# A change to a kernel

A Trainium2 kernel in raw Bass. Each change is traced through the code before it is run; then its result is given, and at the end why.

## The inputs

The reference program's inputs, by name, type and shape:

~~~text
x: float32 [64, 128, 128]
ctx_512: float32 [64, 120, 64]
L0_xattn_Wq: float32 [128, 128]
L0_xattn_Wkv: float32 [256, 64]
L0_xattn_Wo: float32 [128, 128]
L0_ffn_Wr: float32 [8, 128]
L0_ffn_br: float32 [8]
L0_ffn_W1: float32 [8, 512, 128]
L0_ffn_b1: float32 [8, 512]
L0_ffn_W2: float32 [8, 128, 512]
L0_ffn_b2: float32 [8, 128]
L1_xattn_ln1_g: float32 [128]
L1_xattn_ln1_b: float32 [128]
L1_xattn_ln2_g: float32 [128]
L1_xattn_ln2_b: float32 [128]
L1_xattn_a1_wq: float32 [16, 128, 32]
L1_xattn_a1_wk: float32 [16, 128, 32]
L1_xattn_a1_wv: float32 [16, 128, 32]
L1_xattn_a1_li1_w: float32 [512, 128]
L1_xattn_a1_li1_b: float32 [128]
L1_xattn_a1_lnx_g: float32 [128]
L1_xattn_a1_lnx_b: float32 [128]
L1_xattn_a1_lny_g: float32 [128]
L1_xattn_a1_lny_b: float32 [128]
L1_xattn_a1_ln3_g: float32 [128]
L1_xattn_a1_ln3_b: float32 [128]
L1_xattn_a1_li2_w: float32 [128, 512]
L1_xattn_a1_li2_b: float32 [512]
L1_xattn_a1_li3_w: float32 [512, 128]
L1_xattn_a1_li3_b: float32 [128]
L1_xattn_a2_wq: float32 [16, 128, 32]
L1_xattn_a2_wk: float32 [16, 64, 32]
L1_xattn_a2_wv: float32 [16, 64, 32]
L1_xattn_a2_li1_w: float32 [512, 128]
L1_xattn_a2_li1_b: float32 [128]
L1_xattn_a2_lnx_g: float32 [128]
L1_xattn_a2_lnx_b: float32 [128]
L1_xattn_a2_lny_g: float32 [64]
L1_xattn_a2_lny_b: float32 [64]
L1_xattn_a2_ln3_g: float32 [128]
L1_xattn_a2_ln3_b: float32 [128]
L1_xattn_a2_li2_w: float32 [128, 512]
L1_xattn_a2_li2_b: float32 [512]
L1_xattn_a2_li3_w: float32 [512, 128]
L1_xattn_a2_li3_b: float32 [128]
L1_ffn_router_w: float32 [128, 64]
L1_ffn_w1: float32 [64, 128, 128]
L1_ffn_w2: float32 [64, 64, 128]
~~~

## The kernel

This version passes the check below. Parts that the changes do not touch are left out, as marked.

~~~python
import concourse.bass as bass
from concourse import mybir
from contextlib import ExitStack
F32 = mybir.dt.float32
BF16 = mybir.dt.bfloat16
I32 = mybir.dt.int32
U32 = mybir.dt.uint32
ALU = mybir.AluOpType
ACT = mybir.ActivationFunctionType
AX = mybir.AxisListType
P = 128
TOK = 128
CTX = 120
LAT = 64
HEADS = 16
NG = 4
D0 = 8
D1 = 32
E0, FF0 = 8, 512
E1, TOPK, CAP, I1 = 64, 4, 128, 64
EPS = 1e-5
def positive(n):
    return not isinstance(n, int) or n > 0
class Unit:
    def __init__(self, base, i, per, r):
        self.base, self.i, self.per, self.r = base, i, per, r
# ... lines 27 to 30 left out
def build_program(nc, t, out, NB=64):
    NTOK = NB * TOK
    TILES0 = NB + E0
    PAD0 = NTOK
    SLOTS0 = E0 * NTOK + TILES0 * P
    SLOTS1 = E1 * CAP
    CROWS = TOPK * NTOK
# ... lines 38 to 41 left out
    list1_d = nc.dram_tensor("list1_d", (SLOTS1, 2), F32).ap()
    c_d = nc.dram_tensor("c_d", (CROWS, P), F32).ap()
    y127_d = nc.dram_tensor("y127_d", (E1, P), F32).ap()
    ctx = ExitStack()
    with ctx:
        def sb(name, shape, dt=F32):
            return ctx.enter_context(nc.sbuf_tensor(name, shape, dt))
        def sem(name):
            return ctx.enter_context(nc.semaphore(name))
        xres = sb("xres", [P, NB, P])
# ... lines 52 to 57 left out
        w1_1 = big[:, 0:8192].rearrange("p (e f) -> p e f", e=E1)
        w2_1 = big[:, 8192:12288].rearrange("p (e h) -> p e h", e=E1 // 2)
# ... lines 60 to 73 stand in the diff
        ltri = sb("ltri", [P, P], BF16)
        onesb = sb("onesb", [P, P], BF16)
        zeros = sb("zeros", [P, P])
        wqT0 = sb("wqT0", [P, P])
        wkvT0 = sb("wkvT0", [LAT, 2 * P])
        woT0 = sb("woT0", [P, P])
        wrT0 = sb("wrT0", [P, E0])
        br0 = sb("br0", [P, E0])
        rw1 = sb("rw1", [P, E1])
        wq, wk, wv, li1, li2, li3, bv = ([sb(f"{n}{a}", [P, 512]) for a in (1, 2)]
                                         for n in ("wq", "wk", "wv", "li1", "li2", "li3", "bv"))
        bq, bk, b2c = ([sb(f"{n}{a}", [P, 4]) for a in (1, 2)] for n in ("bq", "bk", "b2c"))
        li1b, li3b, g_ln, b_ln = ([sb(f"{n}{a}", [P, P]) for a in (1, 2)]
                                  for n in ("li1b", "li3b", "g_ln", "b_ln"))
        cols = sb("cols", [P, 2, 6])
        qT = sb("qT", [P, 2, 512])
        kT = sb("kT", [P, 512])
        kbd = sb("kbd", [P, NG, 512])
        vS = sb("vS", [P, 2, 512])
        nmax = sb("nmax", [P, 2, 4])
        prob = sb("prob", [P, 2, 512])
        pT = sb("pT", [P, 2, 512])
        pTm = sb("pTm", [P, 2, 512])
        den = sb("den", [P, 2, HEADS])
        rd = sb("rd", [P, HEADS])
        rdx = sb("rdx", [P, 512])
        rS = sb("rS", [P, 512])
        oT = sb("oT", [P, 2, 512])
        zS = sb("zS", [P, P])
        zT = sb("zT", [P, P])
# ... lines 104 to 107 left out
        xx = sb("xx", [P, P])
        shared = sb("shared", [P, 1024])
        xxb = shared[:, 0:512].rearrange("p (u d) -> p u d", d=P)
        hT = shared[:, 512:1024]
# ... lines 112 to 119 stand in the diff
        xnS = sb("xnS", [P, 2, P])
        xnT = sb("xnT", [P, P])
        st_h, st_x, st_c, st_3, st_n = (sb(n, [P, 10]) for n in
                                        ("st_h", "st_x", "st_c", "st_3", "st_n"))
        lg = sb("lg", [P, E1])
# ... lines 125 to 137 left out
        count1 = sb("count1", [P, E1])
        pos = sb("pos", [P, E1])
# ... lines 140 to 142 left out
        dest = sb("dest", [P, 2, 4], U32)
        pay = sb("pay", [P, 2, TOPK, 2])
# ... lines 145 to 160 left out
        nt_f = sb("nt_f", [1, E0])
        ends = sb("ends", [1, E0])
# ... lines 163 to 168 stand in the diff
        cb = [vS[:, 0, :], vS[:, 1, :], oT[:, 0, :], oT[:, 1, :]]
        poS = pT[:, 0, :].rearrange("p (b d) -> p b d", d=P)
        poT = pT[:, 1, :].rearrange("p (b d) -> p b d", d=P)
        csum2 = prob
# ... lines 173 to 179 stand in the diff
        s_const = sem("s_const")
# ... lines 181 to 184 left out
        s_made = sem("s_made")
        s_init = sem("s_init")
        s_c0 = sem("s_c0")
        s_prep = sem("s_prep")
        s_prep_pe = sem("s_prep_pe")
        s_q, s_k, s_v = sem("s_q"), sem("s_k"), sem("s_v")
        s_kd = [sem(f"s_kd{g}") for g in range(NG)]
# ... lines 192 to 195 left out
        s_pt = [sem("s_pt_even"), sem("s_pt_odd")]
        s_ptm = sem("s_ptm")
        s_pv = sem("s_pv")
        s_rd = sem("s_rd")
# ... lines 200 to 205 stand in the diff
        s_z, s_c = sem("s_z"), sem("s_c")
        s_ht = sem("s_ht")
        s_zT = sem("s_zT")
        s_qps, s_kps, s_vps = sem("s_qps"), sem("s_kps"), sem("s_vps")
# ... lines 210 to 213 left out
        s_xo = sem("s_xo")
        s_3var, s_3rstd = sem("s_3var"), sem("s_3rstd")
        s_z3, s_z3t, s_z3T = sem("s_z3"), sem("s_z3t"), sem("s_z3T")
        s_li2, s_gelu, s_li3 = sem("s_li2"), sem("s_gelu"), sem("s_li3")
        s_ss = sem("s_ss")
        s_sum = sem("s_sum")
        s_nvar, s_nrstd = sem("s_nvar"), sem("s_nrstd")
        s_xn, s_xnt, s_xnT = sem("s_xn"), sem("s_xnt"), sem("s_xnT")
        s_lgps = sem("s_lgps")
        s_lg = sem("s_lg")
        s_v8 = sem("s_v8")
# ... lines 225 to 228 left out
        s_cumr = sem("s_cumr")
        s_dest = sem("s_dest")
        s_xnd = [sem("s_xnd_even"), sem("s_xnd_odd")]
        s_sc = [sem("s_sc_even"), sem("s_sc_odd")]
        s_sc1 = [sem("s_sc1_even"), sem("s_sc1_odd")]
# ... lines 234 to 254 left out
        NINIT = -(-(SLOTS0 // P) // P) + 2
# ... lines 256 to 263 left out
            def n(self, each, k=0):
                return self.i * (self.per * each) + ((self.base + self.off) * each + k)
            def l(self, each, k=0):
                return self.i * (self.per * each) + (self.off * each + k)
            def b(self, each, k=0):
                return self.i * (2 * each) + (self.first * each + k)
            def gb(self, each, k=0):
                return self.i * (2 * each) + ((self.base + self.first) * each + k)
            def pair(self, each):
                return self.i * each + self.first // 2 * each
# ... lines 274 to 286 left out
        def pipeline_b(eng, half):
# ... lines 288 to 291 left out
            def fixed(p):
                def at(d):
                    q = p + d
                    if 2 <= q < 2 * NB - 2:
                        return seq(0, q + 2)
                    ends = {-2: (0, 0, 0), 0: (1, 1, 0), 2 * NB - 1: (2 * NB - 2, NB - 2, 1),
                            2 * NB + 1: (2 * NB - 1, NB - 1, 1)}
                    return Work(0, 4, *ends[q], NB) if q in ends else None
                return at
            for p in range(-6, 10):
                half(fixed(p))
# ... lines 303 to 309 stand in the diff
            for i in range(2):
# ... lines 311 to 325 left out
        def _(sp):
            x_v = t["x"].rearrange("b s d -> s b d")
# ... lines 328 to 333 stand in the diff
                              (rw1, "router")):
                sp.dma_start(dst[:, :], t[name]).then_inc(s_load0, 16)
            sp.dma_start(br0[:, :], t["br0"].partition_broadcast(P)).then_inc(s_load0, 16)
            def load_rest():
                sp.dma_start(xres[:, FIRST:NB, :], x_v[:, FIRST:NB, :]).then_inc(s_x[1], 16)
                sp.dma_start(ctx_sb[:, FIRST:NB, :], c_v[:, FIRST:NB, :]).then_inc(s_x[1], 16)
            def load_layer1():
                for a in range(2):
                    for n, dst in (("wq", wq), ("wk", wk), ("wv", wv), ("li1", li1), ("li2", li2),
                                   ("li3", li3), ("b2c", b2c)):
                        rows = LAT if (a == 1 and n in ("wk", "wv")) else P
                        sp.dma_start(dst[a][0:rows, :], t[f"{n}{a}"]).then_inc(s_load, 16)
                    for n, dst in (("li1b", li1b), ("li3b", li3b), ("g_ln", g_ln), ("b_ln", b_ln)):
                        sp.dma_start(dst[a][:, :], t[f"{n}{a}"].partition_broadcast(P)).then_inc(s_load, 16)
                    for k, n in enumerate(("lnxg", "lnxb", "lnyg", "lnyb", "ln3g", "ln3b")):
# ... lines 349 to 355 stand in the diff
                for at in range(0, rows, P):
                    n = min(P, rows - at)
                    sp.dma_start(list0_rows[at:at + n, :], padlist0[0:n, :]).then_inc(s_init, 16)
                list1_v = list1_d.rearrange("(p e) c -> p (e c)", e=E1)
                sp.dma_start(list1_v, padlist1[:, :].bitcast(F32)).then_inc(s_init, 16)
                sp.dma_start(xn0_d[NTOK:NTOK + P, :], zeros[:, :]).then_inc(s_init, 16)
# ... lines 362 to 411 left out
            def half_b(at):
                y, t3 = at(4), at(-3)
                if y and y.a == 0:
                    if positive(n := y.b(1, -1)):
                        sp.wait_ge(s_x2, n)
# ... lines 417 to 424 stand in the diff
            for s in range(2):
                sp.wait_ge(s_sc1[s], 64 * (NB // 2))
# ... lines 427 to 465 left out
        def _(pe):
# ... lines 467 to 483 left out
            def scores_ahead(u, h, g):
                if g < 2 and u:
                    scores(u, g + 2)
                if g >= 2 and h:
                    scores(h, g - 2)
            def transposes(u, g):
                T = u.T
                pe.wait_ge(s_exp, u.n(4, g + 1))
                if positive(n := u.n(2, g // 2)):
                    pe.wait_ge(s_pt[g % 2], n)
                for c in range(4):
                    last = tr(tbank[g % 2][0:T, c * P:(c + 1) * P],
                              prob[:, g % 2, c * T:(c + 1) * T], ident)
                last.then_inc(s_tr, 1)
# ... lines 498 to 519 left out
            def spread(u):
                pe.wait_ge(s_rd, u.n(1, 1))
                if positive(n := u.n(1, 0)):
                    pe.wait_ge(s_rs, n)
                for g in range(1 if u.base == 0 else 4):
                    w = slice(g * P, (g + 1) * P)
                    last = tr(dbank[:, w], rdx[:, w], ident)
                last.then_inc(s_r, 1)
            def router_transpose(v, b):
                pe.wait_ge(s_xn, v.gb(1, 1))
                tr(b[:, 0:P], xnS[:, v.bs, :], ident).then_inc(s_xnt, 1)
            def router_logits(v, b, w, n):
                pe.wait_ge(s_xnT, v.gb(1, 1))
                mm(b[:, 0:n], xnT[:, :], w[:, :], start=True, stop=True).then_inc(s_lgps, 1)
            def router_counts(v, b, n):
                pe.wait_ge(s_mask, v.gb(1, 1))
# ... lines 536 to 542 stand in the diff
                if h.base == 0:
                    pe.wait_ge(s_c, h.n(1, 1))
                elif h.a:
                    pe.wait_ge(s_c, h.gb(1, 1))
# ... lines 547 to 666 left out
            def project(h, b, w, x, T, done):
                for c in range(4):
# ... lines 669 to 751 stand in the diff
                pe.wait_ge(s_h, u.count(1, 1))
                pe.wait_ge(s_hT, u.count(1, -1))
                pe.nop(nofuse=True)
                tr(bank[4 + q][:, 0:P], glu[:, q, :], ident).then_inc(s_htr, 1)
# ... lines 756 to 804 left out
        def _(act):
# ... lines 806 to 816 left out
            def exps_ahead(u, h, g):
                if g < 2 and u:
                    exps(u, g + 2)
                if g >= 2 and h:
                    exps(h, g - 2)
            def pt_even(u, g):
                act.wait_ge(s_tr, u.n(4, g + 1))
                if positive(n := u.n(4, g - 1)):
                    act.wait_ge(s_pv, n)
                af(pT[0:u.T, 0, :], tbank[0][0:u.T, :], ACT.Copy).then_inc(s_pt[0], 1)
            def copy_spread(t, width):
                act.wait_ge(s_r, t.n(1, 1))
                if positive(n := t.n(1, 0)):
                    act.wait_ge(s_oT, n)
                af(rS[:, 0:width], dbank[:, 0:width], ACT.Copy).then_inc(s_rs, 1)
            def inputs_T(h):
                act.wait_ge(s_ht, h.n(1, 1))
                if h.base == 0 or h.a:
                    af(cT[:, :], m0[0:LAT, P:P + CTX], ACT.Copy)
                af(zT[:, :], m0[:, 0:P], ACT.Copy).then_inc(s_zT, 1)
            def copy_xnT(v, b):
                act.wait_ge(s_xnt, v.gb(1, 1))
                af(xnT[:, :], b[:, 0:P], ACT.Copy).then_inc(s_xnT, 1)
# ... lines 840 to 862 left out
            def relu(u, q):
                act.wait_ge(s_htr, u.count(1, 1))
                if positive(n := u.count(1, -1)):
                    act.wait_ge(s_yps, n)
# ... lines 867 to 908 stand in the diff
                act.wait_ge(s_h, u.count(1, -1))
                af(silu[:, q, 0:I1], bank[2 + q][:, 0:I1], ACT.Silu).then_inc(s_sil, 1)
            def last_slot(u, k, q):
                act.wait_ge(s_y, u.count(1, 1))
                af(ylast[96:128, k, :], bank[6 + q][96:128, 0:P], ACT.Copy).then_inc(s_yl, 1)
# ... lines 914 to 942 left out
        def _(pool):
            g_ = nc.gpsimd
            def rstd(st, rows=P, a=1.0, c=EPS):
                g_.tensor_scalar(st[0:rows, 8:9], st[0:rows, 7:8], a, c, ALU.mult, ALU.add)
                pool.drain()
                return g_.tensor_tensor(st[0:rows, 9:10], st[0:rows, 8:9], neghalf[0:rows, :], ALU.pow)
# ... lines 949 to 955 stand in the diff
                    pool.wait_ge(s_hvar, h2.n(1, 1))
                    pool.nop(nofuse=True)
                    rstd(st_h).then_inc(s_hrstd, 1)
                if t:
                    pool.wait_ge(s_nvar, t.n(1, 1))
# ... lines 961 to 980 left out
            def scatter(u, k, dst, idx):
                pool.wait_ge(s_y, u.count(1, 1))
                pool.nop(nofuse=True)
                g_.indirect_dma_start(out=dst, out_offset=bass.IndirectOffsetOnAxis(
                    ap=idx[:, k:k + 1].bitcast(U32), axis=0), in_=yS[:, k, :], in_offset=None,
                    bounds_check=dst.shape[0] - 1, oob_is_err=False)\
                    .then_inc(s_ysc[k], 16)
            def experts(n, base, src, dst, idx, ready):
# ... lines 989 to 994 left out
                def after(last):
                    for k in range(RING - LAG, RING):
                        scatter(Unit(base, last, RING, k), k, dst, idx)
# ... lines 998 to 1018 stand in the diff
                    if h2.a:
# ... lines 1020 to 1022 left out
                    if h2.a:
# ... lines 1024 to 1046 stand in the diff
                    rstd(st_x)
                    pool.drain()
                    pool.wait_ge(s_ht, h2.n(1, 0))
                    pool.nop(nofuse=True)
                    normalise(zS[:, :], xx[:, :], st_x).then_inc(s_z, 1)
                    if positive(n := h2.l(1, -3)):
                        pool.wait_ge(s_xo, n)
# ... lines 1054 to 1074 stand in the diff
            pool.wait_ge(s_c0, 16 * (CROWS // (4 * P)))
            def indices_there(u, k):
# ... lines 1077 to 1094 left out
        def _(dve):
            v_ = nc.vector
            def after():
                dve.drain()
            def copy(o, i):
                return v_.tensor_copy(o, i)
            def norm_stats(st, src, done, rows=P):
                v_.bn_stats(st[0:rows, 0:6], src)
                after()
                v_.bn_aggr(st[0:rows, 6:8], st[0:rows, 0:6]).then_inc(done, 1)
            def normalise(dst, src, st, rows=P):
                return v_.tensor_scalar(dst, src, st[0:rows, 6:7], st[0:rows, 9:10],
                                        ALU.subtract, ALU.mult)
# ... lines 1108 to 1115 left out
            def maxima_ahead(u, h, g):
                if g < 2 and u:
                    maxima(u, g + 2)
                if g >= 2 and h:
                    maxima(h, g - 2)
            def pt_odd(u, g):
                dve.wait_ge(s_tr, u.n(4, g + 1))
                if positive(n := u.n(4, g - 1)):
                    dve.wait_ge(s_pv, n)
                copy(pT[0:u.T, 1, :], tbank[1][0:u.T, :]).then_inc(s_pt[1], 1)
# ... lines 1126 to 1139 left out
            def finish_core(u, width):
                dve.wait_ge(s_rs, u.n(1, 1))
                dve.wait_ge(s_pv, u.n(4, 4))
                v_.tensor_tensor(oT[:, u.slot, 0:width], obank[:, 0:width], rS[:, 0:width],
                                 ALU.mult).then_inc(s_oT, 1)
            def bcast(col, n):
                return col.unsqueeze(2).to_broadcast([P, 4, n])
            v_.memset(zeros[:, :], 0.0).then_inc(s_made, 1)
            v_.memset(onesb[:, :], 1.0)
            v_.memset(count0[:, :], 0.0)
# ... lines 1150 to 1157 stand in the diff
            v_.tensor_scalar(wqT0[:, :], wqT0[:, :], float(D0) ** -0.5, None, ALU.mult)\
                .then_inc(s_made, 1)
            dve.wait_ge(s_x[0], 32)
            def project_a(h):
                s = h.slot
                dve.wait_ge(s_qps, h.n(1, 1))
# ... lines 1164 to 1262 left out
            v_.tensor_scalar(stile[:, :], etile[:, :], float(NTOK), None, ALU.mult)
            after()
# ... lines 1265 to 1270 stand in the diff
                if a:
                    after()
                copy(tmp[0:rk, :], cols[0:rk, a, 3:4].to_broadcast([rk, P])).then_inc(s_prep, 1)
# ... lines 1274 to 1340 left out
            def second_norm(h):
# ... lines 1342 to 1350 left out
                after()
                norm_stats(st_x, xx[:, :], s_xvar)
# ... lines 1353 to 1372 stand in the diff
                dve.nop(nofuse=True)
                v_.max(out=v8[:, :], in_=lg[:, :])
                after()
                v_.tensor_scalar(nv0[:, :], v8[:, 0:1], -1.0, None, ALU.mult).then_inc(s_v8, 1)
# ... lines 1377 to 1382 left out
                after()
                v_.tensor_reduce(mask_f[:, :], oh4[:, :, :].rearrange("p k e -> p e k"), AX.X, ALU.add)
# ... lines 1385 to 1402 stand in the diff
                v_.tensor_tensor(oh4s[:, :, :], oh4[:, :, :],
                                 posw[:, :].unsqueeze(1).to_broadcast([P, TOPK, E1]), ALU.mult)
# ... lines 1405 to 1408 left out
                v_.tensor_scalar(pay_i[:, s, :, 0], pay_i[:, s, :, 0], 2.0 * P, None, ALU.add)
# ... lines 1410 to 1458 stand in the diff
                    if positive(n := t.l(1, 0)):
                        dve.wait_ge(s_ss, n)
                    v_.tensor_tensor(xo[:, :], m0[:, 0:P], xxb[:, t.ring, :], ALU.add)\
# ... lines 1462 to 1478 stand in the diff
            after()
# ... lines 1480 to 1537 left out
                step_c(0, k)
# ... lines 1539 to 1560 stand in the diff
    for s in range(2):
# ... lines 1562 to 1565 left out
def layouts(np, a):
    c = np.ascontiguousarray
# ... lines 1568 to 1573 stand in the diff
    o["wrT0"] = c(a["L0_ffn_Wr"].T)
# ... lines 1575 to 1605 left out
    NB = a["x"].shape[0]
# ... lines 1607 to 1613 left out
~~~

## The check

Each version is built for the chip and then run in the instruction-level simulator with its race detector on. The run must end, and the outputs must be finite and agree with the reference within bounds. A version can fail by a data race, a semaphore race, a deadlock, NaN or inf, wrong values, a read of memory that it has not written, or a refusal by the build. The simulator fills memory that was never written with NaN and refuses most reads of bytes that still belong to an earlier tile. The race detector takes semaphore waits and drains, with what follows from them, as order. Queue order serves between TensorE's matmuls and transposes, except in the row-tile case below; on another engine it does not order a compute instruction's write after an earlier compute instruction's read, whatever the distance. It also counts as data races, when nothing orders them, two engines on one PSUM bank and 32-partition quadrant, reads included; two matmuls from different row tiles of one tiling mode into one bank and quadrant; and two Pool instructions in which different Q7 cores both read or both write the same 16 partitions, the cores being counted from each operand's start partition. A wait on an engine's compute instruction covers its earlier compute instructions. Most reads of SBUF or PSUM bytes last written under another tensor's name are refused, padding included.

## Change 1, to the kernel above

~~~diff
--- before.py
+++ after.py
@@ -60,14 +60,13 @@
         cst = sb("cst", [P, CST_WIDTH])
         cst_i = sb("cst_i", [P, CSTI_WIDTH], I32)
         ident = cst[:, 0:128]
-        ltri_f = cst[:, 128:256]
-        ones_h = cst[:, 256:384].rearrange("p (g c) -> p g c", g=NG)
-        ones32 = cst[:, 384:416]
-        iota64 = cst[:, 416:480]
-        slot0 = cst[:, 480:488]
-        kmask = cst[:, 488:492]
-        neghalf = cst[:, 493:494]
-        tilenum = cst[0:1, 494:494 + TILES0]
+        ones32 = cst[:, 128:160]
+        iota64 = cst[:, 160:224]
+        slot0 = cst[:, 224:232]
+        kmask = cst[:, 232:236]
+        neghalf = cst[:, 236:237]
+        tilenum = cst[0:1, 238:238 + TILES0]
+        pick = cst[:, 318:830].rearrange("p (c t) -> p c t", c=4)
         padlist0 = cst_i[:, 0:128]
         padlist1 = cst_i[:, 128:256]
         tokid = cst_i[:, 256:258]
@@ -112,8 +111,8 @@
         b2bc0 = shared[:, :].rearrange("p (e d) -> p e d", e=E0)
         xo = sb("xo", [P, P])
         ss = sb("ss", [P, P])
-        ssa = sb("ssa", [P, P])
-        ssb = sb("ssb", [P, P])
+        ssa = woT0
+        ssb = zeros
         xp = sb("xp", [P, 2, P])
         z3 = sb("z3", [P, P])
         z3T = sb("z3T", [P, P])
@@ -163,6 +162,12 @@
         etile, stile, btile = (rS[0:1, at:at + TILES0] for at in (0, P, 2 * P))
         etile_i = sb("etile_i", [1, TILES0], I32)
         base_i = sb("base_i", [1, TILES0], I32)
+        kT2 = pTm
+        pTb = kbd
+        pTmb = (prob, pT)
+        nm = padlist0.bitcast(F32)
+        nmT = padlist1.bitcast(F32)
+        lnden = rdx
         list1 = kbd[:, 0, 0:2 * (E1 + 4)].rearrange("p (e c) -> p e c", c=2)
         list1_i = list1.bitcast(I32)
         y127 = kbd[0:E1, 1, 0:P]
@@ -173,7 +178,9 @@
         acc = pTm[:, 0, :].rearrange("p (b d) -> p b d", d=P)
         acc2 = pTm[:, 1, :].rearrange("p (b d) -> p b d", d=P)
         outS = kT[:, :].rearrange("p (b d) -> p b d", d=P)
-        bank = [ctx.enter_context(nc.psum_tensor(f"bank{i}", [P, 512], F32)) for i in range(8)]
+        core = ctx.enter_context(nc.psum_tensor("core", [P, 4, 512], F32))
+        bank = [core[:, i, :] for i in range(4)]
+        bank += [ctx.enter_context(nc.psum_tensor(f"bank{i}", [P, 512], F32)) for i in range(4, 8)]
         sbank, tbank = bank[0:2], bank[2:4]
         obank, dbank = bank[4], bank[5]
         m0, m1 = bank[6], bank[7]
@@ -200,6 +207,10 @@
         s_r = sem("s_r")
         s_rs = sem("s_rs")
         s_oT = sem("s_oT")
+        s_score, s_nm, s_nmt, s_nmT = sem("s_score"), sem("s_nm"), sem("s_nmt"), sem("s_nmT")
+        s_scoreT, s_pexp, s_pmask = sem("s_scoreT"), sem("s_pexp"), sem("s_pmask")
+        s_den, s_ln, s_rden = sem("s_den"), sem("s_ln"), sem("s_rden")
+        s_val, s_oTb = sem("s_val"), sem("s_oTb")
         s_hvar, s_hrstd = sem("s_hvar"), sem("s_hrstd")
         s_xvar, s_xrstd = sem("s_xvar"), sem("s_xrstd")
         s_cvar, s_crstd = sem("s_cvar"), sem("s_crstd")
@@ -303,7 +314,7 @@
             with eng.Fori(3, NPAIR - 1) as i:
                 for r in range(4):
                     half(lambda d: seq(i, r + d))
-            for p in range(2 * NB - 6, 2 * NB + 7):
+            for p in range(2 * NB - 6, 2 * NB + 8):
                 half(fixed(p))
         def ring_rounds(eng, n, step, after):
             rounds = n // RING
@@ -328,6 +339,7 @@
             c_v = t["ctx"].rearrange("b s d -> s b d")
             sp.dma_start(cst[:, :], t["cst"]).then_inc(s_const, 16)
             sp.dma_start(cst_i[:, :], t["cst_i"]).then_inc(s_const, 16)
+            sp.dma_start(xx[:, :], t["ltri"]).then_inc(s_const, 16)
             sp.dma_start(xres[:, 0:FIRST, :], x_v[:, 0:FIRST, :]).then_inc(s_x[0], 16)
             sp.dma_start(ctx_sb[:, 0:FIRST, :], c_v[:, 0:FIRST, :]).then_inc(s_x[0], 16)
             for dst, name in ((wqT0, "wqT0"), (wkvT0, "wkvT0"), (woT0, "woT0"), (wrT0, "wrT0"),
@@ -349,7 +361,7 @@
                         rows = LAT if (a == 1 and n.startswith("lny")) else P
                         sp.dma_start(cols[0:rows, a, k:k + 1], t[f"{n}{a}"]).then_inc(s_load, 16)
             def start_lists():
-                sp.wait_ge(s_const, 32)
+                sp.wait_ge(s_const, 48)
                 sp.wait_ge(s_made, 2)
                 rows = SLOTS0 // P
                 list0_rows = list0_d.rearrange("(r q) o -> r (q o)", q=P)
@@ -417,8 +429,6 @@
                         sp.nop(nofuse=True)
                     sp.dma_start(yb[:, y.bs, :], y0_d[bass.ds(y.batch * P, P), :])\
                         .then_inc(s_y0[y.bs], 16)
-                if at(1):
-                    spread_keys(at(1))
                 if t3 and t3.a:
                     store_xn(t3, xn1_d)
             pipeline_b(sp, half_b)
@@ -536,7 +546,7 @@
                 mm(b[:, 0:n], ltri[:, :], mask_b[:, 0:n], start=True, stop=True)
                 mm(b[:, n:2 * n], onesb[:, :], mask_b[:, 0:n], start=True, stop=True)\
                     .then_inc(s_cum, 1)
-            pe.wait_ge(s_const, 32)
+            pe.wait_ge(s_const, 48)
             pe.wait_ge(s_load0, 16 * 6)
             pe.wait_ge(s_made, 4)
             def inputs_T(h):
@@ -669,83 +679,122 @@
                     last = mm(b[:, c * T:(c + 1) * T], w[:, c * P:(c + 1) * P], x,
                               start=True, stop=True)
                 last.then_inc(done, 1)
+            def score_rows(u):
+                s, T = u.slot, u.T
+                pe.wait_ge(s_q, u.n(1, 1))
+                pe.wait_ge(s_k, u.n(1, 1))
+                if positive(n := u.l(2, 0)):
+                    pe.wait_ge(s_pexp, n)
+                for c in range(4):
+                    for g in range(NG):
+                        r = slice(32 * g, 32 * g + 32)
+                        last = mm(core[:, g, c * T:(c + 1) * T], qT[r, s, c * P:(c + 1) * P],
+                                  kT2[r, s, c * T:(c + 1) * T], start=True, stop=True)
+                last.then_inc(s_score, 1)
+            def denominators(t):
+                pe.wait_ge(s_pexp, t.l(2, 2))
+                for g in range(NG):
+                    for c in range(4):
+                        last = mm(dbank[32 * c:32 * c + 32, g * P:(g + 1) * P],
+                                  ones32[0:t.T, :], pTb[0:t.T, g, c * P:(c + 1) * P],
+                                  start=True, stop=True)
+                last.then_inc(s_den, 1)
+            def values_b(t):
+                s, T = t.slot, t.T
+                pe.wait_ge(s_v, t.n(1, 1))
+                if t.a == 0:
+                    pe.wait_ge(s_pmask, t.b(2, 2))
+                for g in range(NG):
+                    w = pTb[:, g, :] if t.a else pTmb[g // 2][:, g % 2, :]
+                    for c in range(4):
+                        last = mm(obank[32 * c:32 * c + 32, g * P:(g + 1) * P],
+                                  vS[0:T, s, (4 * c + g) * 32:(4 * c + g + 1) * 32],
+                                  w[0:T, c * P:(c + 1) * P], start=True, stop=True)
+                last.then_inc(s_val, 1)
+            def score_columns(u):
+                s, T = u.slot, u.T
+                pe.wait_ge(s_nmT, u.l(1, 1))
+                for c in range(4):
+                    for g in range(NG):
+                        r = slice(32 * g, 32 * g + 32)
+                        mm(core[0:T, g, c * P:(c + 1) * P], kT2[r, s, c * T:(c + 1) * T],
+                           qT[r, s, c * P:(c + 1) * P], start=(c == 0), stop=False,
+                           skip_group_check=True)
+                    for g in range(NG):
+                        r = slice(32 * g, 32 * g + 32)
+                        last = mm(core[0:T, g, c * P:(c + 1) * P], pick[r, c, 0:T], nmT[r, :],
+                                  start=False, stop=(c == 3), skip_group_check=True)
+                last.then_inc(s_scoreT, 1)
             def half_b(at):
-                u, t, t2, t3, t4, h, h2 = at(0), at(-1), at(-2), at(-3), at(-4), at(1), at(2)
+                u, t, t2, t3, t4, t5, h, h2 = (at(0), at(-1), at(-2), at(-3), at(-4), at(-5),
+                                               at(1), at(2))
                 y = cT if h and h.a else zT
-                scores_ahead(u, h, 0)
                 if u:
-                    transposes(u, 0)
+                    score_rows(u)
+                if t:
+                    if u:
+                        pe.wait_ge(s_v, u.n(1, 1))
+                    denominators(t)
+                    values_b(t)
+                if t3:
+                    pe.wait_ge(s_gelu, t3.l(1, 1))
+                if t2:
+                    pe.wait_ge(s_z3, t2.l(1, 1))
+                    tr(m1[:, 0:P], z3[:, :], ident).then_inc(s_z3t, 1)
+                if t4 and t4.a:
+                    pe.wait_ge(s_xn, t4.gb(1, 1))
+                    tr(m1[:, P:2 * P], xnS[:, t4.bs, :], ident).then_inc(s_xnt, 1)
+                if t2:
+                    pe.wait_ge(s_z3T, t2.l(1, 1))
+                if t4 and t4.a:
+                    pe.wait_ge(s_xnT, t4.gb(1, 1))
+                if t3:
+                    for c in range(4):
+                        last = mm(m1[:, 0:P], hT[:, c * P:(c + 1) * P], li3[t3.a][:, c * P:(c + 1) * P],
+                                  start=(c == 0), stop=(c == 3))
+                    last.then_inc(s_li3, 1)
                 if h:
                     pe.wait_ge(s_zT, h.n(1, 1))
-                    project(h, m0, wq[h.a], zT[:, :], TOK, s_qps)
+                if u:
+                    pe.wait_ge(s_nm, u.l(1, 1))
+                    tr(m0[:, 0:P], nm[:, :], ident).then_inc(s_nmt, 1)
+                if h:
+                    if t:
+                        pe.wait_ge(s_ln, t.l(1, 1))
+                    project(h, dbank, wk[h.a][0:h.rk, :], y[:, :], h.T, s_kps)
+                if u:
+                    score_columns(u)
+                if h:
+                    if t:
+                        pe.wait_ge(s_oTb, t.l(1, 1))
+                    project(h, obank, wq[h.a], zT[:, :], TOK, s_qps)
                 if t2:
                     if t3:
                         pe.wait_ge(s_sum, t3.l(1, 1))
-                    pe.wait_ge(s_z3, t2.l(1, 1))
-                    tr(m1[:, 0:P], z3[:, :], ident).then_inc(s_z3t, 1)
-                if t:
-                    if t4 and t4.a:
-                        pe.wait_ge(s_lg, t4.gb(1, 1))
-                    spread(t)
-                    values(t, 3)
-                if h:
-                    pe.wait_ge(s_q, h.n(1, 1))
-                    project(h, m0, wk[h.a][0:h.rk, :], y[:, :], h.T, s_kps)
-                scores_ahead(u, h, 1)
-                if u:
-                    transposes(u, 1)
-                if t2:
-                    pe.wait_ge(s_z3T, t2.l(1, 1))
                     for c in range(4):
                         last = mm(m1[:, c * P:(c + 1) * P], li2[t2.a][:, c * P:(c + 1) * P],
                                   z3T[:, :], start=True, stop=True)
                     last.then_inc(s_li2, 1)
-                if h:
-                    pe.wait_ge(s_k, h.n(1, 1))
-                    mm(m0[0:h.T, :], y[:, :], wv[h.a][0:h.rk, :], start=True, stop=True)\
-                        .then_inc(s_vps, 1)
-                if u:
-                    values(u, 0)
-                scores_ahead(u, h, 2)
-                if u:
-                    transposes(u, 2)
                 if t:
-                    if h:
-                        pe.wait_ge(s_v, h.n(1, 1))
-                    pe.wait_ge(s_oT, t.n(1, 1))
+                    pe.wait_ge(s_oTb, t.l(1, 1))
                     for g in range(4):
                         last = mm(m0[:, 0:P], oT[:, t.slot, g * P:(g + 1) * P],
                                   li1[t.a][:, g * P:(g + 1) * P], start=(g == 0), stop=(g == 3))
                     last.then_inc(s_li1, 1)
-                if t and (t3 and t3.a or t4 and t4.a):
-                    pe.wait_ge(s_rs, t.n(1, 1))
-                if t3 and t3.a:
-                    router_transpose(t3, dbank)
+                if h:
+                    pe.wait_ge(s_k, h.n(1, 1))
+                    mm(dbank[0:h.T, :], y[:, :], wv[h.a][0:h.rk, :], start=True, stop=True)\
+                        .then_inc(s_vps, 1)
+                if t:
+                    pe.wait_ge(s_xo, t.l(1, 1))
                 if t4 and t4.a:
-                    router_counts(t4, dbank, E1)
-                if u:
-                    values(u, 1)
-                scores_ahead(u, h, 3)
-                if u:
-                    transposes(u, 3)
-                if t2:
-                    pe.wait_ge(s_gelu, t2.l(1, 1))
-                    for c in range(4):
-                        last = mm(m1[:, 0:P], hT[:, c * P:(c + 1) * P], li3[t2.a][:, c * P:(c + 1) * P],
-                                  start=(c == 0), stop=(c == 3))
-                    last.then_inc(s_li3, 1)
-                if t3 and t3.a:
-                    router_logits(t3, dbank, rw1, E1)
-                if u:
-                    values(u, 2)
+                    router_logits(t4, m0, rw1, E1)
+                    pe.wait_ge(s_lg, t4.gb(1, 1))
+                if t5 and t5.a:
+                    router_counts(t5, m0, E1)
+                    pe.wait_ge(s_cumr, t5.gb(1, 1))
                 if h2:
-                    if t:
-                        pe.wait_ge(s_xo, t.l(1, 1))
-                    elif h:
-                        pe.wait_ge(s_v, h.n(1, 1))
                     inputs_T(h2)
-                if t4 and t4.a:
-                    pe.wait_ge(s_cumr, t4.gb(1, 1))
             pipeline_b(pe, half_b)
             pe.wait_ge(s_w1, 32)
             def glu_t(u, q):
@@ -867,42 +916,52 @@
                 af(h0T[:, q, :], bank[4 + q][:, :], ACT.Relu).then_inc(s_hT, 1)
             ring_rounds(act, TILES0, lambda i, k, more: relu(Unit(0, i, RING, k), k % 2),
                         lambda last: None)
+            def keys(h):
+                act.wait_ge(s_kps, h.l(1, 1))
+                T = h.T
+                for c in range(4):
+                    last = af(kT2[:, h.slot, c * T:(c + 1) * T], dbank[:, c * T:(c + 1) * T],
+                              ACT.Identity, bias=bk[h.a][:, c:c + 1])
+                last.then_inc(s_k, 1)
             def half_b(at):
-                u, t, t2, t3, t4, h, h2 = at(0), at(-1), at(-2), at(-3), at(-4), at(1), at(2)
-                if u:
-                    pt_even(u, 0)
+                u, t, t2, t4, t5, h = at(0), at(-1), at(-2), at(-4), at(-5), at(1)
+                if h:
+                    inputs_T(h)
+                if t:
+                    act.wait_ge(s_den, t.l(1, 1))
+                    af(lnden[:, :], dbank[:, :], ACT.Ln).then_inc(s_ln, 1)
+                    act.wait_ge(s_ln, t.l(1, 1))
+                    if positive(n := t.l(1, 0)):
+                        act.wait_ge(s_oTb, n)
+                    af(rS[:, :], lnden[:, :], ACT.Exp, scale=-1.0).then_inc(s_rden, 1)
                 if t2:
                     act.wait_ge(s_z3t, t2.l(1, 1))
                     af(z3T[:, :], m1[:, 0:P], ACT.Copy).then_inc(s_z3T, 1)
-                if t:
-                    copy_spread(t, 512)
-                exps_ahead(u, h, 0)
-                exps_ahead(u, h, 1)
                 if t4 and t4.a:
-                    act.wait_ge(s_v8, t4.b(1, 1))
+                    act.wait_ge(s_xnt, t4.gb(1, 1))
+                    af(xnT[:, :], m1[:, P:2 * P], ACT.Copy).then_inc(s_xnT, 1)
+                if u:
+                    act.wait_ge(s_nmt, u.l(1, 1))
+                    af(nmT[:, :], m0[:, 0:P], ACT.Copy).then_inc(s_nmT, 1)
+                if h:
+                    keys(h)
+                if u:
+                    act.wait_ge(s_scoreT, u.l(1, 1))
+                    if positive(n := u.l(1, 0)):
+                        act.wait_ge(s_val, n)
+                    for k in range(2):
+                        af(pTb[0:u.T, 2 * k:2 * k + 2, :], core[0:u.T, 2 * k:2 * k + 2, :], ACT.Exp)\
+                            .then_inc(s_pexp, 1)
+                if t5 and t5.a:
+                    act.wait_ge(s_v8, t5.b(1, 1))
                     af(expl[:, :], lg[:, :], ACT.Exp, bias=nv0[:, :], accum_out=esum[:, :])
                     af(e4[:, :], v8[:, 0:TOPK], ACT.Exp, bias=nv0[:, :]).then_inc(s_el, 1)
                 if t2:
                     act.wait_ge(s_li2, t2.l(1, 1))
-                    if positive(n := t2.l(1, 0)):
-                        act.wait_ge(s_li3, n)
                     for c in range(4):
                         last = af(hT[:, c * P:(c + 1) * P], m1[:, c * P:(c + 1) * P], ACT.Gelu,
                                   bias=b2c[t2.a][:, c:c + 1])
                     last.then_inc(s_gelu, 1)
-                if u:
-                    pt_even(u, 2)
-                exps_ahead(u, h, 2)
-                if t3 and t3.a:
-                    copy_xnT(t3, dbank)
-                exps_ahead(u, h, 3)
-                if t3 and t3.a:
-                    act.wait_ge(s_lgps, t3.gb(1, 1))
-                    if positive(n := t3.b(1, 0)):
-                        act.wait_ge(s_dest, t3.gb(1, 0))
-                    af(lg[:, :], dbank[:, 0:E1], ACT.Copy).then_inc(s_lg, 1)
-                if h2:
-                    inputs_T(h2)
             pipeline_b(act, half_b)
             def silu_part(u, q):
                 act.wait_ge(s_hps, u.count(1, 1))
@@ -949,7 +1008,7 @@
             def normalise(dst, src, st, rows=P):
                 return g_.tensor_scalar(dst, src, st[0:rows, 6:7], st[0:rows, 9:10],
                                         ALU.subtract, ALU.mult)
-            pool.wait_ge(s_const, 32)
+            pool.wait_ge(s_const, 48)
             def half_a(at):
                 t, t3, h2 = at(-1), at(-3), at(2)
                 if h2:
@@ -998,21 +1057,32 @@
                 ring_rounds(pool, n, step, after)
             for s in range(2):
                 pool.wait_ge(s_xnd[s], 16 * (NB // 2))
+            pool.wait_ge(s_c0, 16 * (CROWS // (4 * P)))
             experts(TILES0, 0, xn0_d, y0_d, ids,
                     lambda u, k: pool.wait_ge(s_ids[k], u.i * 16 + 16))
-            def mask_chunk(u, g):
-                pool.wait_ge(s_pt[g % 2], u.n(2, g // 2 + 1))
+            def mask_pair(u, k):
+                pool.wait_ge(s_pexp, u.l(2, k + 1))
                 pool.nop(nofuse=True)
-                pool.wait_ge(s_pv, u.n(4, g - 1))
-                pool.nop(nofuse=True)
-                g_.affine_select(out=pTm[:, g % 2, :], in_=pT[:, g % 2, :], compare_op=ALU.is_gt,
-                                 fill=0.0, base=0, pattern=[[0, 4], [-1, P]],
-                                 channel_multiplier=1).then_inc(s_ptm, 1)
+                if k == 0 and positive(n := u.l(1, 0)):
+                    pool.wait_ge(s_val, n)
+                    pool.nop(nofuse=True)
+                g_.affine_select(out=pTmb[k][:, :, :].rearrange("p g (c s) -> p (g c) s", c=4),
+                                 in_=pTb[:, 2 * k:2 * k + 2, :].rearrange("p g (c s) -> p (g c) s", c=4),
+                                 compare_op=ALU.is_gt, fill=0.0, base=0, pattern=[[0, 8], [-1, P]],
+                                 channel_multiplier=1).then_inc(s_pmask, 1)
             def half_b(at):
-                u, t, t2, t3, t5, h2 = at(0), at(-1), at(-2), at(-3), at(-5), at(2)
-                masked = u and u.a == 0
-                if masked:
-                    mask_chunk(u, 0)
+                u, t, t2, t3, t6, h2 = at(0), at(-1), at(-2), at(-3), at(-6), at(2)
+                if t2:
+                    g_.tensor_tensor(ssa[:, :], xxb[:, t2.ring, :], xo[:, :], ALU.add)
+                    pool.drain()
+                    if t2.a:
+                        g_.tensor_tensor(ssb[:, :], ssa[:, :], xres[:, t2.batch, :], ALU.add)
+                        pool.drain()
+                    if positive(n := t2.l(1, 0)):
+                        pool.wait_ge(s_sum, n)
+                        pool.nop(nofuse=True)
+                    g_.tensor_tensor(ss[:, :], (ssb if t2.a else ssa)[:, :], li3b[t2.a][:, :], ALU.add)\
+                        .then_inc(s_ss, 1)
                 if h2:
                     pool.wait_ge(s_hvar, h2.n(1, 1))
                     pool.nop(nofuse=True)
@@ -1024,23 +1094,10 @@
                         pool.wait_ge(s_cvar, h2.b(1, 1))
                         pool.nop(nofuse=True)
                         rstd(st_c, CTX).then_inc(s_crstd, 1)
-                if masked:
-                    mask_chunk(u, 1)
                 if t3 and t3.a:
                     pool.wait_ge(s_nvar, t3.gb(1, 1))
                     pool.nop(nofuse=True)
                     rstd(st_n).then_inc(s_nrstd, 1)
-                if t2:
-                    g_.tensor_tensor(ssa[:, :], xxb[:, t2.ring, :], xo[:, :], ALU.add)
-                    pool.drain()
-                    if t2.a:
-                        g_.tensor_tensor(ssb[:, :], ssa[:, :], xres[:, t2.batch, :], ALU.add)
-                        pool.drain()
-                    if positive(n := t2.l(1, 0)):
-                        pool.wait_ge(s_sum, n)
-                        pool.nop(nofuse=True)
-                    g_.tensor_tensor(ss[:, :], (ssb if t2.a else ssa)[:, :], li3b[t2.a][:, :], ALU.add)\
-                        .then_inc(s_ss, 1)
                 if h2:
                     pool.wait_ge(s_xvar, h2.l(1, 1))
                     pool.nop(nofuse=True)
@@ -1054,21 +1111,21 @@
                         pool.nop(nofuse=True)
                     g_.tensor_tensor(xxb[:, h2.ring, :], xx[:, :], li1b[h2.a][:, :], ALU.add)\
                         .then_inc(s_xxb, 1)
-                if masked:
-                    mask_chunk(u, 2)
-                    mask_chunk(u, 3)
+                if t6 and t6.a:
+                    pool.wait_ge(s_dest, t6.gb(1, 1))
+                    pool.nop(nofuse=True)
+                    for k in range(TOPK):
+                        g_.indirect_dma_start(out=list1_d, out_offset=bass.IndirectOffsetOnAxis(
+                            ap=dest[:, t6.bs, k:k + 1], axis=0), in_=pay[:, t6.bs, k, :],
+                            in_offset=None, bounds_check=SLOTS1 - 1, oob_is_err=False)\
+                            .then_inc(s_sc1[t6.bs], 16)
+                if u and u.a == 0:
+                    mask_pair(u, 0)
+                    mask_pair(u, 1)
                 if t:
                     pool.wait_ge(s_3var, t.l(1, 1))
                     pool.nop(nofuse=True)
                     rstd(st_3).then_inc(s_3rstd, 1)
-                if t5 and t5.a:
-                    pool.wait_ge(s_dest, t5.gb(1, 1))
-                    pool.nop(nofuse=True)
-                    for k in range(TOPK):
-                        g_.indirect_dma_start(out=list1_d, out_offset=bass.IndirectOffsetOnAxis(
-                            ap=dest[:, t5.bs, k:k + 1], axis=0), in_=pay[:, t5.bs, k, :],
-                            in_offset=None, bounds_check=SLOTS1 - 1, oob_is_err=False)\
-                            .then_inc(s_sc1[t5.bs], 16)
             pipeline_b(pool, half_b)
             for s in range(2):
                 pool.wait_ge(s_xnd[s], 16 * NB)
@@ -1150,8 +1207,8 @@
             v_.memset(count1[:, :], 0.0)
             v_.memset(vS[:, :, :], 0.0)
             v_.memset(kbd[:, :, :], 0.0).then_inc(s_made, 1)
-            dve.wait_ge(s_const, 32)
-            copy(ltri[:, :], ltri_f).then_inc(s_made, 1)
+            dve.wait_ge(s_const, 48)
+            copy(ltri[:, :], xx[:, :]).then_inc(s_made, 1)
             for s in range(2):
                 copy(pay_i[:, s, :, 0], cst_i[:, 258 + 4 * s:262 + 4 * s])
             dve.wait_ge(s_load0, 16 * 6)
@@ -1265,6 +1322,8 @@
             v_.scalar_tensor_tensor(base_i[:, :], btile[:, :], float(P), stile[:, :], ALU.mult, ALU.add)
             copy(etile_i[:, :], etile[:, :]).then_inc(s_map, 1)
             SCALE = float(D1) ** -0.5
+            dve.wait_ge(s_init, 16 * NINIT)
+            v_.memset(nm[:, :], 0.0)
             dve.wait_ge(s_load, 16 * N_LOADS)
             for a in range(2):
                 rk = LAT if a else P
@@ -1353,20 +1412,12 @@
             def queries(h):
                 dve.wait_ge(s_qps, h.n(1, 1))
                 v_.tensor_tensor(qT[:, h.slot, :].rearrange("p (c t) -> p c t", c=4),
-                                 m0[:, :].rearrange("p (c t) -> p c t", c=4),
+                                 obank[:, :].rearrange("p (c t) -> p c t", c=4),
                                  bcast(bq[h.a][:, :], TOK), ALU.add).then_inc(s_q, 1)
-            def keys(h):
-                T = h.T
-                dve.wait_ge(s_kps, h.l(1, 1))
-                dve.wait_ge(s_kd[3], h.n(16, 0))
-                v_.tensor_tensor(kT[:, 0:4 * T].rearrange("p (c t) -> p c t", c=4),
-                                 m0[:, 0:4 * T].rearrange("p (c t) -> p c t", c=4),
-                                 bcast(bk[h.a][:, :], T), ALU.add).then_inc(s_k, 1)
             def values(h):
                 T = h.T
                 dve.wait_ge(s_vps, h.l(1, 1))
-                dve.wait_ge(s_pv, h.n(4, -4))
-                v_.tensor_tensor(vS[0:T, h.slot, :], m0[0:T, :], bv[h.a][0:T, :], ALU.add)\
+                v_.tensor_tensor(vS[0:T, h.slot, :], dbank[0:T, :], bv[h.a][0:T, :], ALU.add)\
                     .then_inc(s_v, 1)
             def choose(v):
                 dve.wait_ge(s_lg, v.gb(1, 1))
@@ -1385,18 +1436,18 @@
                 after()
                 copy(mask_b[:, :], mask_f[:, :]).then_inc(s_mask, 1)
             def positions(v):
-                if positive(n := v.pair(64)):
-                    dve.wait_ge(s_sc1[v.bs], n)
                 dve.wait_ge(s_cum, v.gb(1, 1))
-                v_.tensor_tensor(pos[:, :], dbank[:, 0:E1], count1[:, :], ALU.add)
-                after()
-                v_.tensor_tensor(count1[:, :], dbank[:, E1:2 * E1], count1[:, :], ALU.add)\
+                v_.tensor_tensor(pos[:, :], m0[:, 0:E1], count1[:, :], ALU.add)
+                after()
+                v_.tensor_tensor(count1[:, :], m0[:, E1:2 * E1], count1[:, :], ALU.add)\
                     .then_inc(s_cumr, 1)
                 v_.scalar_tensor_tensor(posw[:, :], pos[:, :], float(E1), iota64, ALU.mult, ALU.add)
                 v_.scalar_tensor_tensor(over[:, :], pos[:, :], float(CAP), mask_f[:, :],
                                         ALU.is_ge, ALU.mult).then_inc(s_pos, 1)
             def destinations(v):
                 s = v.bs
+                if positive(n := v.pair(64)):
+                    dve.wait_ge(s_sc1[v.bs], n)
                 dve.wait_ge(s_pos, v.b(1, 1))
                 dve.wait_ge(s_el, v.b(1, 1))
                 v_.reciprocal(rsum[:, :], esum[:, :])
@@ -1410,49 +1461,47 @@
                 v_.tensor_scalar(pay[:, s, :, 1], e4[:, :], rsum[:, :], None, ALU.mult)
                 after()
                 copy(dest[:, s, :], dest_f[:, :]).then_inc(s_dest, 1)
+            def row_maxima(u):
+                T = u.T
+                dve.wait_ge(s_score, u.l(1, 1))
+                v_.tensor_reduce(nm[:, :].rearrange("p (g k) -> p g k", g=NG)[:, :, 0:4],
+                                 core[:, :, 0:4 * T].rearrange("p g (c t) -> p g c t", c=4),
+                                 AX.X, ALU.max, negate=True).then_inc(s_nm, 1)
             def half_b(at):
-                u, t, t2, t3, t4, t5 = at(0), at(-1), at(-2), at(-3), at(-4), at(-5)
+                u, t, t2, t3, t4, t5, t6 = (at(0), at(-1), at(-2), at(-3), at(-4), at(-5), at(-6))
                 h, h2 = at(1), at(2)
-                maxima_ahead(u, h, 0)
                 if t2:
                     dve.wait_ge(s_3rstd, t2.l(1, 1))
                     normalise(z3[:, :], xo[:, :], st_3).then_inc(s_z3, 1)
-                if h:
-                    queries(h)
+                if u:
+                    row_maxima(u)
+                if t:
+                    dve.wait_ge(s_rden, t.l(1, 1))
+                    dve.wait_ge(s_val, t.l(1, 1))
+                    v_.tensor_tensor(oT[:, t.slot, :], obank[:, :], rS[:, :], ALU.mult)\
+                        .then_inc(s_oTb, 1)
+                if t3:
+                    dve.wait_ge(s_ss, t3.l(1, 1))
+                    dve.wait_ge(s_li3, t3.l(1, 1))
+                    dst = xres[:, t3.batch, :] if t3.a else xp[:, t3.bs, :]
+                    v_.tensor_tensor(dst, m1[:, 0:P], ss[:, :], ALU.add).then_inc(s_sum, 1)
+                    after()
+                    if t3.a:
+                        norm_stats(st_n, xres[:, t3.batch, :], s_nvar)
                 if h2:
-                    if h2.a:
-                        dve.wait_ge(s_sum, t3.l(1, 1))
-                        dve.nop(nofuse=True)
                     first_norm(h2)
                     if h2.a:
                         context_norm(h2, 0)
-                if t:
-                    finish_core(t, 512)
-                if t3 and t3.a:
-                    dve.wait_ge(s_sum, t3.l(1, 1))
-                    dve.nop(nofuse=True)
-                    norm_stats(st_n, xres[:, t3.batch, :], s_nvar)
-                if h:
-                    keys(h)
-                maxima_ahead(u, h, 1)
-                if t4 and t4.a:
-                    choose(t4)
-                if u:
-                    pt_odd(u, 1)
-                if h:
-                    values(h)
+                if t6 and t6.a:
+                    destinations(t6)
+                if t5 and t5.a:
+                    choose(t5)
                 if h2:
                     second_norm(h2)
-                if t3 and t3.a:
-                    dve.wait_ge(s_nrstd, t3.gb(1, 1))
-                    dve.wait_ge(s_xnd[t3.bs], t3.pair(16) + 16 * (NB // 2))
-                    normalise(xnS[:, t3.bs, :], xres[:, t3.batch, :], st_n).then_inc(s_xn, 1)
-                if t5 and t5.a:
-                    destinations(t5)
-                maxima_ahead(u, h, 2)
-                if h2:
                     if h2.a:
                         context_norm(h2, 1)
+                if h:
+                    queries(h)
                 if t:
                     dve.wait_ge(s_li1, t.n(1, 1))
                     dve.wait_ge(s_xxb, t.l(1, 1))
@@ -1462,17 +1511,17 @@
                         .then_inc(s_xo, 1)
                     after()
                     norm_stats(st_3, xo[:, :], s_3var)
-                maxima_ahead(u, h, 3)
-                if u:
-                    denominators(u)
-                    pt_odd(u, 3)
+                if h:
+                    values(h)
                 if t4 and t4.a:
-                    positions(t4)
-                if t2:
-                    dve.wait_ge(s_ss, t2.l(1, 1))
-                    dve.wait_ge(s_li3, t2.l(1, 1))
-                    dst = xres[:, t2.batch, :] if t2.a else xp[:, t2.bs, :]
-                    v_.tensor_tensor(dst, m1[:, 0:P], ss[:, :], ALU.add).then_inc(s_sum, 1)
+                    dve.wait_ge(s_lgps, t4.gb(1, 1))
+                    copy(lg[:, :], m0[:, 0:E1]).then_inc(s_lg, 1)
+                if t5 and t5.a:
+                    positions(t5)
+                if t3 and t3.a:
+                    dve.wait_ge(s_nrstd, t3.gb(1, 1))
+                    dve.wait_ge(s_xnd[t3.bs], t3.pair(16) + 16 * (NB // 2))
+                    normalise(xnS[:, t3.bs, :], xres[:, t3.batch, :], st_n).then_inc(s_xn, 1)
             pipeline_b(dve, half_b)
             dve.wait_ge(s_l1, 16)
             v_.memset(list1[:, E1:E1 + 4, :], 0.0)
@@ -1539,22 +1588,21 @@
             with dve.Fori(1, NB // RC) as i:
                 for k in range(RC):
                     step_c(i, k)
-CST_WIDTH = 494 + 80
+CST_WIDTH = 238 + 80 + 512
 CSTI_WIDTH = 256 + 2 + 8
 def constants(np, NB):
     ntok = NB * TOK
     c = np.zeros((P, CST_WIDTH), np.float32)
     p = np.arange(P)
     c[:, 0:128] = np.eye(P)
-    c[:, 128:256] = p[:, None] < p[None, :]
-    for g in range(NG):
-        c[:, 256 + 32 * g + 8 * g:256 + 32 * g + 8 * g + 8] = 1.0
-    c[:, 384:416] = 1.0
-    c[:, 416:480] = np.arange(E1)
-    c[:, 480:488] = np.arange(E0) * ntok
-    c[:, 488:492] = (p[:, None] // D0) % 4 == np.arange(4)
-    c[:, 493] = -0.5
-    c[:, 494:574] = np.arange(80)
+    c[:, 128:160] = 1.0
+    c[:, 160:224] = np.arange(E1)
+    c[:, 224:232] = np.arange(E0) * ntok
+    c[:, 232:236] = (p[:, None] // D0) % 4 == np.arange(4)
+    c[:, 236] = -0.5
+    c[:, 238:318] = np.arange(80)
+    for k in range(4):
+        c[p % 32 == k, 318 + 128 * k:318 + 128 * k + 128] = 1.0
     n = np.zeros((P, CSTI_WIDTH), np.int32)
     n[:, 0:128] = ntok + np.arange(P)
     n[:, 128:256:2] = (TOPK * ntok + p)[:, None]
@@ -1568,6 +1616,7 @@
     o = {"x": a["x"], "ctx": a["ctx_512"]}
     NB = a["x"].shape[0]
     o["cst"], o["cst_i"] = constants(np, NB)
+    o["ltri"] = np.triu(np.ones((P, P), np.float32), 1)
     o["wqT0"] = c(a["L0_xattn_Wq"].T)
     o["wkvT0"] = c(a["L0_xattn_Wkv"].T)
     o["woT0"] = c(a["L0_xattn_Wo"].T.reshape(4, 4, D0, P).transpose(1, 0, 2, 3).reshape(P, P))
~~~

### Trace

1. Hunks in order.
- Constants: `cst` is re-laid; `ltri_f` and `ones_h` go; `pick` is `cst[:, 318:830]`.
- `ssa = woT0`, `ssb = zeros`.
- Aliases `kT2 = pTm`, `pTb = kbd`, `pTmb = (prob, pT)`, `nm`/`nmT` on `padlist0`/`padlist1`, `lnden = rdx`.
- Banks 0 to 3 become one tensor `core`.
- Twelve new semaphores.
- The tail of `pipeline_b` gains a position.
- SP: a DMA of `ltri` into `xx` on `s_const`; `spread_keys` leaves `half_b`.
- Waits on `s_const` go from 32 to 48 on SP, PE, Pool, DVE.
- PE: `score_rows`, `denominators`, `values_b`, `score_columns`, new `half_b`.
- ACT: `keys`, Ln and Exp of the denominators, Exp of `core`.
- Pool: wait on `s_c0`, `mask_pair`, `ss` block moved to the top, scatter at `t6`.
- DVE: memset of `nm`, `row_maxima`, new `half_b`; `pos` read from `m0`.
- Host: `CST_WIDTH`, `o["ltri"]`.

2. Constants and build. `CST_WIDTH` = 238+80+512 = 830; `tilenum` ends at 238+72 = 310, below 318. Three DMAs give `s_const` 48. `cst` grows 1024 bytes, `ssa` and `ssb` free 1024. PSUM stays at 4+4 banks. `score_rows` slices both operands at partition 32g, the row-tile form that the Trainium skill, "TensorE: Matmul & The Clock Gate", describes; each g has its own bank of `core`. `denominators` and `values_b` write column tiles at 32c. Each DVE instruction has one PSUM input; Pool touches none.

3. Aliases. Does the memset of `nm` meet the list DMAs? `dve.wait_ge(s_init, 16 * NINIT)` precedes it; SLOTS0/P = 584 rows gives 5 DMAs plus 2, and NINIT = 5+2 = 7. `zeros` feeds an `s_init` DMA and presumably the `c_d` fill; the added `pool.wait_ge(s_c0, ...)` covers the fill; the lines of the fill are left out. `row_maxima` writes columns 32g+c of `nm`, the rest stay 0; `pick[r, c]` selects row 32g+c of `nmT`. `pTb` is written on `0:u.T` and read on `0:t.T`.

4. Counts. Unit q is `u` at position q and `t` at q+1; `l(e, k)` is taken as rank·e+k.

5. `core` across positions. `score_rows(u)` waits `s_pexp` ≥ `u.l(2,0)`: both Exps of the previous unit, which followed `s_scoreT`. `score_columns` waits `s_nmT`, which follows `s_nmt`, `s_nm`, and the read of `core` by `row_maxima`. `start=(c == 0)` clears each bank on the quadrants of `0:T` (four for T = 120 or 128); c = 1..3 overwrite, the `pick` matmuls add. A bank always keeps row tile g, so no bank sees two row tiles.

6. `dbank`. `denominators(t)` follows `pe.wait_ge(s_v, u.n(1, 1))`, the last DVE read. The key projection follows `s_ln`; the `wv` matmul follows `s_k`; `values(h)` follows `s_vps`. At the first `h` no `t` exists. Each hand-over has its wait.

7. `obank`. `values_b(t)` comes after `score_rows(u)` has waited `s_q` for `u`, the last `queries` read. The query projection waits `s_oTb`. On the last unit no `h` projected the position before, and the li1 step waited `s_oTb`.

8. `m0`. ACT `inputs_T(h)` reads, PE waits `s_zT`, transposes `nm`; ACT copies; `score_columns` waits `s_nmT` before li1; `s_xo` precedes the logits, `s_lg` the counts, `s_cumr` the `inputs_T(h2)` write. On the tail the previous position ends on `s_cumr` or `s_lg` or `s_xo`. The chain is unbroken.

9. `m1`. The z3 transpose follows `s_gelu` for `t3`, the last Gelu read. Do the copy of `m1[:, 0:P]` by ACT and the PE write of `m1[:, P:2*P]` meet in one bank?
- PE: `tr(m1[:, 0:P], z3...).then_inc(s_z3t, 1)`, then `pe.wait_ge(s_xn, t4.gb(1, 1))`, then `tr(m1[:, P:2 * P], xnS...)`.
- ACT: `act.wait_ge(s_z3t, t2.l(1, 1))`, then `af(z3T[:, :], m1[:, 0:P], ACT.Copy)`.

10. Does `s_xn` order the PE write after that copy? `s_xn` for `t4` was raised by DVE one position earlier, when the unit was `t3`, before this copy could be issued. `pe.wait_ge(s_z3T, ...)` stands after the second transpose. The other way round, ACT waits `s_xnt` only after the z3T copy. ACT's earlier waits (`s_ht`, `s_den`, `s_ln`, `s_oTb` at `t.l(1, 0)`) cover PE instructions older than both transposes.

11. Both accesses cover partitions 0 to 127 of bank 7. The Trainium skill, "PSUM — Partial Sum Buffer", states that a different address in the same bank and quadrant still collides, and the check counts such a pair. The pair exists wherever `t2` exists and `t4.a` is 1. By `ends`, q = 1 is absent and a = 1 units start a few positions on, so the pair occurs within the prologue `range(-6, 10)` or the first loop trips, and at every second position after. Unordered: a PSUM bank conflict.

12. Is there an earlier stop? Pool's first block reads `xo` for `t2`: Pool waited `s_3var` for that unit at the end of the previous position. `ss` is rewritten after `s_sum` ≥ `t2.l(1, 0)`, raised by DVE for `t3` after `s_ss` of `t3` (previous position) and `s_li3`; PE's li3 needs `s_z3T`, which needs `s_z3` at the top of DVE's half. No cycle. DVE's `xo` write waits `s_ss` ≥ `t.l(1, 0)`, which is `t2`, same position.

13. Further cycles. DVE `oT` waits `s_rden` and `s_val`; `values_b` waits `s_pmask` raised by Pool last position. PE's `s_nm` comes from DVE early. `choose(t5)` raises `s_v8`; ACT's `expl` reads `lg` before Gelu. `router_counts(t5)` needs `s_mask` from `choose`, whose middle lines are left out. `first_norm` and `second_norm` are left out too.

14. Other suspicions. `lg` is now rewritten by DVE for `t4` when `t4.a`; ACT read it one position earlier, for the unit then `t5`; `destinations(t6)` waits `s_el` earlier in this half, which closes it. `kT2[slot]` is rewritten by `keys(h)`; its reader `score_columns(t)` precedes the projection behind `s_kps`. `qT` likewise through `s_qps`. ACT's Exp rewrites `pTb` after `s_val` of `t`, which followed `s_pmask` when `t.a == 0`. `mask_pair` waits `s_val`. `nm` is rewritten after `s_score`, behind the earlier transpose. `lnden` is reread after `s_ln`; its rewrite follows `s_den`, whose PE waited `s_oTb`, behind `s_rden`. `vS[slot]` follows `s_vps`, behind `values_b(t)`.

15. Semaphores with new sources. `s_k` changes engine between phases; phase order rests on lines left out. The Ln of a masked layer's denominator uses unmasked `pTb`, a sum with a term of 1, finite.

16. Weighing. The build should accept the operands and no cycle showed in the printed lines. The conflict of steps 9 to 11 lacks an order on every schedule and is met early in `pipeline_b`. A wrong but finite value would show only at the end. The forecast is a data race on bank 7 between the `xnS` transpose and the `z3T` copy.

Verdict before the run: it fails with a data race (chance of passing: 9 in 100).

### Result

The version failed with a data race.

~~~text
PsumBankConflict: PSUM bank conflict (core 0): Activation READ(bank7) and the earlier PE WRITE(bank7) both use PSUM bank 7, partitions 0-31, and nothing orders them: the earlier instruction is PE instruction #4488 and engine Activation is only synchronized with PE instructions through #4487.
Prior Instruction I-5494 :  PE Matmult wait:S[s_xn]>=65 out=[dt.float32@bank7_set+128:[[512, 128], [1, 128]]] in=[dt.float32@cst_set:[[830, 128], [1, 128]], dt.float32@xnS_set:[[256, 128], [1, 128]]] start_tensor_calc=True stop_tensor_calc=True is_transpose=True tile_size=(128, 128) tile_position=(0, 0)  update:S[s_xnt]++1
Current Instruction I-8768 : ACT Activation wait:S[s_z3t]>=6 out=[dt.float32@z3T_set:[[128, 128], [1, 128]]] in=[dt.float32@bank7_set:[[512, 128], [1, 128]], 0, 1, 0] func=ActivationFunctionType.Copy  update:S[s_z3T]++1
~~~

## Trying a fix

Steps 9 to 11 found this fault: PE instruction #4488 is the `xnS` transpose waiting `s_xn` for 65, while the ACT copy waiting `s_z3t` for 6 covers PE only through #4487. Issuing that transpose first puts it behind the same `s_z3t` wait.

~~~diff
--- before.py
+++ after.py
@@ -739,10 +739,10 @@
                 if t3:
                     pe.wait_ge(s_gelu, t3.l(1, 1))
+                if t4 and t4.a:
+                    pe.wait_ge(s_xn, t4.gb(1, 1))
+                    tr(m1[:, P:2 * P], xnS[:, t4.bs, :], ident).then_inc(s_xnt, 1)
                 if t2:
                     pe.wait_ge(s_z3, t2.l(1, 1))
                     tr(m1[:, 0:P], z3[:, :], ident).then_inc(s_z3t, 1)
-                if t4 and t4.a:
-                    pe.wait_ge(s_xn, t4.gb(1, 1))
-                    tr(m1[:, P:2 * P], xnS[:, t4.bs, :], ident).then_inc(s_xnt, 1)
                 if t2:
                     pe.wait_ge(s_z3T, t2.l(1, 1))
~~~

With the order exchanged, `s_z3t` covers both PE writes before either ACT copy, and PE waits for both copies before li3. `s_xn` comes from the previous DVE half, so no cycle arises and no count changes. The first `a = 1` unit stopped the run, so the router path, the tail and the later phases remain unproved; that is the main risk. Chance of passing: 72 in 100.

The patched version passed the check.

The pass confirms that the exchange cures the fault: `s_z3t` now covers both PE writes before either ACT read. The patched version was not run on a chip. It gives up the overlap of the `z3T` copy with the `xnS` transpose, and puts the z3 transpose behind `s_xn`. Waiting for `s_xnt` before that copy would also serve. That the first `a = 1` unit stopped the run is likely, read from the count on `s_xn`.

## Why change 1 failed

The rule is the check's: two engines on one PSUM bank and quadrant need an order, whichever columns they touch. The Trainium skill, "PSUM — Partial Sum Buffer", agrees: a collision brings an error status and wrong reads. A run on a chip could go wrong in this way whenever the two accesses overlap. Before the change, the `xnS` transpose went to `dbank`, behind `s_rs`, so it never shared a bank with the `z3T` copy.

The trace in hindsight. The forecast was right, and steps 9 to 11 decided it. In step 15 the "term of 1" is 1 only up to rounding, because `score_columns` computes the scores anew before the `pick` matmuls add the negated maxima; the finiteness stands. Step 6 rests the write of `dbank` by `denominators(t)` on the wait for `s_v`, which stands under `if u:`. Where no `u` exists, the wait on `s_pexp` gives the order, because that count follows `s_nm`, which DVE raises after the read. Step 4 guessed the rank; steps 3, 13 and 15 rested on left-out lines. The patched version differs only in the order of the two transposes with their waits, so the simulator found no fault in those places.

To carry over. When a change packs two TensorE results into different columns of one PSUM bank, check that the reader of the first and the TensorE write of the second are ordered one way or the other wherever they share a 32-partition quadrant. A wait for the reader's own columns alone does not give that order when the second write is issued after them.
